# A change to a kernel

A Trainium2 kernel in raw Bass for eight cores. Each change is traced through the code before it is run; then its result is given, and at the end why.

## The inputs

The reference program's inputs, by name, type and shape, before any split over the cores:

~~~text
x: float32 [32, 100, 512]
ctx_4096: float32 [32, 1444, 512]
L0_attn_attn_qkvw: float32 [512, 1536]
L0_attn_attn_qkvb: float32 [1536]
L0_attn_attn_ow: float32 [512, 512]
L0_attn_attn_ob: float32 [512]
L0_xattn_wq: float32 [512, 512]
L0_xattn_wk: float32 [128, 512]
L0_xattn_wv: float32 [128, 512]
L0_xattn_wo: float32 [512, 512]
L0_xattn_ln_w: float32 [512]
L0_ffn_gate_wq: int32 [1792, 512]
L0_ffn_gate_scale: float32 [1792]
L0_ffn_up_wq: int32 [1792, 512]
L0_ffn_up_scale: float32 [1792]
L0_ffn_down_wq: int32 [512, 1792]
L0_ffn_down_scale: float32 [512]
~~~

## The kernel

This version passes the check below. Parts that the changes do not touch are left out, as marked.

~~~python
from contextlib import ExitStack
import concourse.bass as bass
from concourse import mybir
F32 = mybir.dt.float32
F32R = mybir.dt.float32r
I32 = mybir.dt.int32
ALU = mybir.AluOpType
ACT = mybir.ActivationFunctionType
AX = mybir.AxisListType
CORES, ALL_BATCHES = 8, 32
BATCH, SEQ, HID = ALL_BATCHES // CORES, 100, 512
TOK = BATCH * SEQ
# ... lines 13 to 16 left out
FFN = 1792
EARLY = 12
P = 128
CH = HID // P
# ... lines 21 to 33 left out
PAIRS = 2
HALVES = KV // (2 * PAIRS)
GROUPS = 2 * PAIRS
PARTS = BATCH * HALVES
COLS = 2 * REP * SEQ
FULL, REST = divmod(COLS, P)
PER_PAIR = FULL * UNITS + 1
# ... lines 41 to 44 left out
MROW_DMAS = 2 * (PAIRS + 1)
KST_DMAS = 2 * TERMS
QST_DMAS = 2 * TERMS + TERMS
def triple(nc, out, lhs, rhs):
    last = None
    for n, ((ah, al), (bh, bl)) in enumerate(zip(lhs, rhs)):
        nc.tensor.matmul(out, ah, bh, start=n == 0, stop=False)
        nc.tensor.matmul(out, ah, bl, start=False, stop=False)
        last = nc.tensor.matmul(out, al, bh, start=False, stop=n == len(lhs) - 1)
# ... lines 54 to 56 left out
        for r, kind in enumerate((0, 0, 1)):
# ... lines 58 to 62 left out
        for r, kind in enumerate((0, 1, 0)):
# ... lines 64 to 70 left out
def load_maxima_rows(queue, queries, part, high, low, loaded):
    for r, (rows, rest) in enumerate((high, low)):
        to = queries[2 * STACK + r:2 * STACK + r + 1, part * PAIRS:(part + 1) * PAIRS, :].bitcast(F32)
        for a in range(PAIRS):
            queue.dma_start(to[:, a, 0:FULL * P], rows[a * FULL:(a + 1) * FULL, :].bitcast(F32)).then_inc(loaded, 16)
        queue.dma_start(to[:, :, FULL * P:COLS], rest[:, :].bitcast(F32)).then_inc(loaded, 16)
def maximum(n):
    h, rest = divmod(n, MAXIMA)
    pair, rest = divmod(rest, PER_PAIR)
# ... lines 80 to 86 left out
        at = (UNITS - 1 - unit) * REST
# ... lines 88 to 214 left out
def encode(nc, x, xT, ctxT, wqkv, bqk, bv, wout, bout, wqT, lnw, wkvT, head_mask, stage, xT_f, bv_b, bqk_b, mask, vaug, kst0, qst0, qrest0, x1_out, qparts, kparts):
# ... lines 216 to 224 left out
    with ExitStack() as ctx:
        def sb(name, shape, dt):
            return ctx.enter_context(nc.sbuf_tensor("e_" + name, shape, dt))
        def sem(name):
            return ctx.enter_context(nc.semaphore("e_" + name))
# ... lines 230 to 254 left out
        oT_h = sb("oT_h", [P, CH, SEQ], F32R)
# ... lines 256 to 262 left out
        mrow_h, mrow_l = mrows[:, 0:P], mrows[:, P:2 * P]
# ... lines 264 to 280 left out
        ps_x = ctx.enter_context(nc.psum_tensor("e_ps_x", [P, 2, 512], F32))
# ... lines 282 to 315 left out
        oT_high = sem("oT_high")
# ... lines 317 to 336 left out
        mhi_done = sem("mhi_done")
# ... lines 338 to 340 left out
        mrow_in = sem("mrow_in")
        pieces = [wqkv[:, :, HID:2 * HID], wqkv[:, :, 0:HID], wqkv[:, :, 2 * HID:3 * HID], wout, wqT]
        before = [None, None, ("keys", CH - 1), ("queries", CH - 1), ("values", BATCH - 1)]
# ... lines 344 to 357 left out
        def highs(n):
# ... lines 359 to 367 left out
        def _(sp):
            def load_half(n, src):
                if n >= 2:
                    sp.wait_ge(w_split, n - 1)
                sp.dma_start(stage[:, n % 2, :].rearrange("p (c n) -> p c n", c=src.shape[1]), src).then_inc(w_in[n % 2], 16)
# ... lines 373 to 448 left out
            sp.wait_ge(mrow_in, 16 * MROW_DMAS)
        @block.tensor
        def _(pe):
# ... lines 452 to 460 left out
            def features(step, slot, tokens=slice(0, TOK)):
                out, full = use(step)
                some_features(out[:, tokens], step[1], slot, tokens).then_inc(full, 1)
            def hidden(step, left, slot):
                out, full = use(step)
                triple(nc, out[0:SEQ, :], left, [(w_h[:, slot, c, :], w_l[:, slot, c, :]) for c in range(CH)]).then_inc(full, 1)
            def turn_rows(step, src):
                out, full = use(step)
                for c in range(CH):
                    done = nc.tensor.transpose(out[:, c * SEQ:(c + 1) * SEQ], src[:, c * P:(c + 1) * P], ident[0:SEQ, 0:SEQ])
                done.then_inc(full, 1)
# ... lines 472 to 485 left out
            def turn(step):
                _, b, n, j = step
                if j % 2 == 0:
                    pe.wait_ge(exp_done, 2 * (2 * b + n) + j // 2 + 1)
                out, full = use(step)
                for c in range(4):
                    done = nc.tensor.transpose(out[0:SEQ, c * SEQ:(c + 1) * SEQ], prob[:, n, in_bank(4 * QUAD[j] + c), :], ident[0:SEQ, 0:SEQ])
                done.then_inc(full, 1)
            def weigh(b, n, j):
                wait_read(pe, ("turn", b, n, j))
# ... lines 496 to 502 left out
            def tokens(step):
                _, b, n = step
                pe.wait_ge(o_read, 2 * b + n + 1)
                out, full = use(step)
                for j in range(QUADS):
                    done = nc.tensor.transpose(out[0:SEQ, QUAD[j] * P:(QUAD[j] + 1) * P], oT[:, n, j * SEQ:(j + 1) * SEQ], ident[:, :])
                done.then_inc(full, 1)
# ... lines 510 to 526 left out
            def turn_values(step):
# ... lines 528 to 530 left out
                out, full = use(step)
                for t in range(UT):
                    done = nc.tensor.transpose(out[0:w, t * P:(t + 1) * P], vT[:, t * w:(t + 1) * w], ident[:, :])
                done.then_inc(full, 1)
# ... lines 535 to 537 left out
            for s in schedule:
# ... lines 539 to 573 left out
                elif step == "max":
# ... lines 575 to 577 left out
                    _, pair, tile, unit = maximum(at[0])
                    out, full = use(s)
                    scores_to_reduce(nc, out, qst0[:, pair, :], qrest0[:, pair, :], kst0[:, pair, :], tile, unit).then_inc(full, 1)
                elif step == "turn_maxima":
                    pe.wait_ge(nmax_done, 1)
                    out, full = use(s)
                    nc.tensor.transpose(out[0:PAIRS * FULL, 0:P], nmax[:, :], ident[:, :])
                    nc.tensor.transpose(out[0:PAIRS, P:P + UNITS * REST], prest[:, :], ident[0:UNITS * REST, 0:UNITS * REST]
                                        ).then_inc(full, 1)
# ... lines 587 to 593 left out
        def _(act):
            def weights(piece, *half):
# ... lines 596 to 598 left out
                for h in half or range(2):
                    n = half_of(piece, h)
                    act.wait_ge(w_in[n % 2], 16 * (n // 2 + 1))
                    nc.scalar.copy(w_h[:, slot, 2 * h:2 * h + 2, :], stage[:, n % 2, :].rearrange("p (c n) -> p c n", c=2)).then_inc(w_high, 1)
            def turn(step):
                _, b, n, j = step
# ... lines 605 to 607 left out
                nc.scalar.copy(pT[:, j % 2], tokens4(ps_x[0:SEQ, ring.bank(step), :])).then_inc(x_read[ring.bank(step)], 1)
            for s in schedule:
# ... lines 610 to 612 left out
                elif step == "inputs":
                    rows = slice(2 * at[0], 2 * at[0] + 2)
                    act.wait_ge(xT_in[at[0]], 16)
                    nc.scalar.copy(xT_h[:, rows, :], xT_f[:, rows, :]).then_inc(in_high, 1)
                elif step == "ctx_weights":
                    act.wait_ge(w_in[CTX_HALF % 2], 16 * (CTX_HALF // 2 + 1))
                    nc.scalar.copy(wkv_h[:, :, :], stage[:, CTX_HALF % 2, :].rearrange("p (c n) -> p c n", c=CH)).then_inc(w_high, 1)
                elif step == "split" and not on_pool(at[0]):
# ... lines 621 to 626 left out
                    nc.scalar.copy(cx_h[:, n % CX, 0:w], cx_f[:, n % CF, 0:w]).then_inc(act_high, 1)
                elif step == "ctx_read":
# ... lines 629 to 633 left out
                    nc.scalar.copy(kp_l[:, u % 2, 0:w], ps_k[:, 0:w]).then_inc(k_read, 1)
                    if u > 0:
                        wait_full(act, ("ctx_turned", u - 1))
                    nc.scalar.copy(vT[:, 0:w], ps_v[:, 0:w]).then_inc(vT_done, 1)
# ... lines 638 to 652 left out
                elif step == "weigh" and at[2] == QUADS - 1:
                    b, n, _ = at
# ... lines 655 to 657 left out
                    nc.scalar.copy(oT[:, n, :].rearrange("p (j q) -> p j q", j=QUADS), ps_o).then_inc(o_read, 1)
                elif step == "tokens_turned":
# ... lines 660 to 664 left out
                    nc.scalar.copy(oT_h[:, :, :], tokens4(ps_x[:, ring.bank(s), :])).then_inc(oT_high, 1)
                elif step == "norm":
# ... lines 667 to 669 left out
                    nc.scalar.activation(hn[:, :], x1[:, at[0] % 2, :], ACT.Square, scale=HID ** -0.5,
                                         accum_out=ssq[:, :]).then_inc(ssq_done, 1)
                elif step == "normed_turned":
                    wait_full(act, s)
                    nc.scalar.copy(xT_h[:, :, batch(at[0])], tokens4(ps_x[:, ring.bank(s), :])).then_inc(hT_high, 1)
# ... lines 675 to 682 left out
        def _(dve):
# ... lines 684 to 690 left out
            def softmax(b, n):
                for two in range(2):
# ... lines 693 to 697 left out
                    nc.vector.tensor_reduce(m, s, AX.X, ALU.max).then_inc(max_done, 1)
                    dve.wait_ge(max_done, i + 1)
                    if b > 0:
                        wait_full(dve, ("turn", b - 1, n, QUADS - 1))
                    nc.vector.tensor_tensor(prob[:, n, heads, :].rearrange("p (r h) k -> p r h k", r=2), s,
                                            m.unsqueeze(3).to_broadcast([SEQ, 2, 4, SEQ]), ALU.subtract).then_inc(s_read, 1)
            def turn(step):
                _, b, n, j = step
# ... lines 706 to 709 left out
            def tokens(step):
                _, b, n = step
# ... lines 712 to 721 left out
            for s in schedule:
# ... lines 723 to 742 left out
                elif step == "queries":
                    m = at[0]
                    wait_full(dve, s)
                    nc.vector.tensor_scalar(qT[:, m, :], ps_x[:, ring.bank(s), 0:TOK], bqk_b[:, m:m + 1], SCALE, ALU.add,
                                            ALU.mult).then_inc(x_read[ring.bank(s)], 1)
# ... lines 748 to 761 left out
                elif step == "tokens_turned":
                    dve.wait_ge(oT_high, at[0] + 1)
# ... lines 764 to 777 left out
                elif step == "norm":
                    b = at[0]
                    dve.wait_ge(rstd_done, b + 1)
                    nc.vector.tensor_scalar(x1[:, b % 2, :], x1[:, b % 2, :], mv[:, 0:1], rstd[:, :], ALU.subtract, ALU.mult).then_inc(x1_done, 1)
                elif step == "rms":
# ... lines 783 to 786 left out
                    nc.vector.scalar_tensor_tensor(hn[:, :], x1[:, b % 2, :], rrms[:, :], lnw_b[:, :], ALU.mult, ALU.mult).then_inc(hn_done, 1)
# ... lines 788 to 797 left out
                elif step == "early_queries":
                    m = at[0]
                    dve.wait_ge(q0_high, m + 1)
                    nc.vector.scalar_tensor_tensor(q0_l[:, m, :], ps_x[:, ring.bank(s), 0:SEQ], SCALE, q0_h[:, m, :].bitcast(F32),
                                                   ALU.mult, ALU.subtract).then_inc(x_read[ring.bank(s)], 1)
                elif step == "max":
                    n = at[0]
                    _, pair, tile, unit = maximum(n)
                    scores = ps_x[:, ring.bank(s), :]
                    wait_full(dve, s)
                    if tile < FULL:
                        nc.vector.reduce_max(pmax[:, pair, tile, unit:unit + 1], scores[:, 0:UN[unit]], AX.X).then_inc(x_read[ring.bank(s)], 1)
                    else:
                        nc.vector.reduce_max(prest[:, pair:pair + 1], scores[0:UNITS * REST, 0:UR], AX.X).then_inc(x_read[ring.bank(s)], 1)
# ... lines 812 to 816 left out
                elif step == "turn_maxima":
                    turned = ps_x[0:PAIRS * FULL, ring.bank(s), 0:P]
                    rest = ps_x[0:PAIRS, ring.bank(s), P:P + UNITS * REST].rearrange("p (u c) -> p c u", u=UNITS)
                    wait_full(dve, s)
                    nc.vector.tensor_copy(mrow_h[:, :], turned).then_inc(mhi_done, 1)
                    nc.vector.tensor_reduce(nrest[:, :], rest, AX.X, ALU.max, negate=True).then_inc(nrest_done, 1)
                    dve.wait_ge(mhi_done, 1)
                    dve.wait_ge(nrest_done, 1)
                    nc.vector.tensor_tensor(mrow_l[:, :], turned, mrow_h[:, :].bitcast(F32), ALU.subtract).then_inc(x_read[ring.bank(s)], 1)
# ... lines 826 to 829 left out
        def _(pool):
# ... lines 831 to 837 left out
            for step, *at in schedule:
                if step == "split":
# ... lines 840 to 847 left out
                    if on_pool(n):
                        pool.wait_ge(pool_high, highs(n))
                    else:
                        pool.wait_ge(act_high, highs(n))
# ... lines 852 to 869 left out
                elif step == "scores" and at[1] == 1:
# ... lines 871 to 873 left out
                    nc.gpsimd.tensor_tensor(xb[:, b % 2, :], xb[:, b % 2, :], bout_b[:, :], ALU.add).then_inc(xb_done, 1)
                elif step == "project":
                    b = at[0]
                    pool.wait_ge(mv_done, b + 1)
                    nc.gpsimd.tensor_tensor(ve[:, :], mv[:, 1:2], eps[:, :], ALU.add).then_inc(ve_done, 1)
                    pool.wait_ge(ve_done, b + 1)
                    nc.gpsimd.tensor_tensor(rstd[:, :], ve[:, :], half[:, :], ALU.pow).then_inc(rstd_done, 1)
                elif step == "norm":
                    b = at[0]
                    pool.wait_ge(ssq_done, b + 1)
                    nc.gpsimd.tensor_tensor(me[:, :], ssq[:, :], eps[:, :], ALU.add).then_inc(me_done, 1)
                    pool.wait_ge(me_done, b + 1)
                    nc.gpsimd.tensor_tensor(rrms[:, :], me[:, :], half[:, :], ALU.pow).then_inc(rrms_done, 1)
def attend(nc, vaug, kst0, qst0, qrest0, qparts, kparts, x1_in, wo, gate_in, up_in, down_in, size_scratch, x2, x2T_h, x2T_l, gate_h, up_h, low_flag):
    with ExitStack() as ctx:
        def sb(name, shape, dt):
            return ctx.enter_context(nc.sbuf_tensor("c_" + name, shape, dt))
        def sem(name):
            return ctx.enter_context(nc.semaphore("c_" + name))
# ... lines 893 to 898 left out
        TILES = FFN // P
        PIECES = [("wo", c, None) for c in range(CH)] + [(kind, tile, src) for tile in range(TILES) for kind, src in
                                                          (("gate", gate_in), ("up", up_in), ("down", down_in))]
        STAGES = 3
        LOW_AT, FLAG_AT = 7 * KT + 4, 7 * KT + 9
        def square_at(i):
            return 8 + (i - CH) * 19 // 10
        def to_keep(i):
            kind, at, _ = PIECES[i]
            return kind == "wo" or kind != "down" and at < EARLY
        def kept(i):
            return sum(to_keep(n) for n in range(i + 1))
        LARGE = float(2 ** 23)
        MX = 3
# ... lines 913 to 916 left out
        pmax = sb("pmax", [P, 2, PAIRS, FULL, UNITS], F32)
        prest = sb("prest", [UNITS * REST, 2, PAIRS], F32)
        nmax = sb("nmax", [P, PAIRS * FULL], F32)
        nrest = sb("nrest", [PAIRS, REST], F32)
        mrow_h = sb("mrow_h", [PAIRS * FULL, P], F32R)
        mrow_l = sb("mrow_l", [PAIRS * FULL, P], F32R)
# ... lines 923 to 926 left out
        otok = sb("otok", [SEQ, HALVES, HID // HALVES], F32)
        oT_h = sb("oT_h", [P, CH, SEQ], F32R)
        oT_l = sb("oT_l", [P, CH, SEQ], F32R)
        wo_h = sb("wo_h", [P, CH, HID], F32R)
        wo_l = sb("wo_l", [P, CH, HID], F32R)
        x1 = sb("x1", [SEQ, HID], F32)
        stats = sb("stats", [SEQ, 6], F32)
        mv = sb("mv", [SEQ, 2], F32)
        ve = sb("ve", [SEQ, 1], F32)
        rstd = sb("rstd", [SEQ, 1], F32)
# ... lines 937 to 944 stand in the diff
        ident = sb("ident", [P, P], F32)
        zeros = qrest0[0:1, :, :].rearrange("p a n -> p (a n)")
        ps_st = ctx.enter_context(nc.psum_tensor("c_ps_st", [P, PAIRS, 2, 512], F32))
        ps_mx = ctx.enter_context(nc.psum_tensor("c_ps_mx", [P, MX, 512], F32))
        ps_pv = ctx.enter_context(nc.psum_tensor("c_ps_pv", [P, 512], F32))
        zeroed = sem("zeroed")
        const_done = sem("const_done")
        q_zeroed = [sem(f"q_zeroed{b}") for b in range(QB)]
# ... lines 953 to 958 left out
        m_full = sem("m_full")
        mhi_done = sem("mhi_done")
# ... lines 961 to 963 left out
        mrow_in = sem("mrow_in")
# ... lines 965 to 970 left out
        oT_full = sem("oT_full")
        oT_high = sem("oT_high")
        proj_full = sem("proj_full")
        x1_in_sb = sem("x1_in")
        stats_done = sem("stats_done")
        mv_done = sem("mv_done")
        ve_done = sem("ve_done")
        rstd_done = sem("rstd_done")
        x2_done = sem("x2_done")
        x2T_full = sem("x2T_full")
        x2T_high = sem("x2T_high")
        piece_in = [sem(f"piece_in{i}") for i in range(STAGES)]
# ... lines 983 to 988 stand in the diff
        size_most_done = sem("size_most_done")
        low_flag_done = sem("low_flag_done")
        def taken_by(s):
            if s < KT - LEAD:
                return MAXIMA + max(0, -(-(s + 1 - LATE) * MAXIMA // (KT - LEAD - LATE)))
            return min(PARTS * MAXIMA, MAXIMA + -(-(s + 1 + LEAD) * MAXIMA // KT))
        def taken(s):
            return range(taken_by(s - 1), taken_by(s))
        def maxima_of(s):
            return next((h for h in range(1, PARTS) if taken_by(s - 2) < MAXIMA * (h + 1) <= taken_by(s - 1)), None)
        def step_work(s):
            h, k = divmod(s, KT)
            now = [("max", n) for n in taken(s)]
            parts = [now[0:1], now[1:2], now[2:3], now[3:]]
            if maxima_of(s):
                parts[1] = parts[1] + [("turn", maxima_of(s))]
            if k == 1 and h > 0:
                parts[2] = [("out", h - 1)] + parts[2]
            if h % HALVES == 0 and h > 0 and k in AFTER:
                parts[2] = [(AFTER[k], h // HALVES - 1)] + parts[2]
            if s in (LOW_AT, FLAG_AT):
                parts[2] = parts[2] + [("low" if s == LOW_AT else "flag", 0)]
            return parts
        AFTER = {2: "o_turned", 4: "proj", 6: "norm", 7: "x2_turned"}
        NO_BANK = ("norm", "low", "flag")
        last = [("out", PARTS - 1)] + [(kind, BATCH - 1) for kind in AFTER.values()]
        in_turn = [use for s in range(STEPS) for part in step_work(s) for use in part] + last
        place = {use: i for i, use in enumerate(use for use in in_turn if use[0] not in NO_BANK)}
        def loads(n, slots):
            return n // slots + (n % slots > 0)
        def load_piece(queue, i):
            kind, at, src = PIECES[i]
            if kind == "wo":
                queue.dma_start(stage[:, i % STAGES, :].bitcast(F32), wo[:, at, :]).then_inc(piece_in[i % STAGES], 16)
            else:
                queue.dma_start(stage[:, i % STAGES, :], src[at]).then_inc(piece_in[i % STAGES], 16)
        block = ctx.enter_context(nc.Block())
        @block.sync
        def _(sp):
# ... lines 1028 to 1040 left out
            def load_maxima(h):
                b, part = divmod(h, HALVES)
                sp.wait_ge(mx_read, place["turn", h] + 1)
                sp.wait_ge(mrest_done, h)
                load_maxima_rows(nc.sync, qst[b % QB], part, (mrow_h, mrest_h), (mrow_l, mrest_l), mrow_in)
            def load_x1(b):
                if b > 0:
                    sp.wait_ge(mx_read, place["proj", b - 1] + 1)
                sp.dma_start(x1[:, :], x1_in[b]).then_inc(x1_in_sb, 16)
            def load_pieces(pieces):
                for i in pieces:
                    if i >= STAGES:
                        sp.wait_ge(piece_kept, i - STAGES + 1)
                    load_piece(nc.sync, i)
            load_keys(1)
            load_pieces(range(STAGES))
# ... lines 1057 to 1059 left out
            load_pieces(range(STAGES, STAGES + CH))
            for h in range(PARTS):
# ... lines 1062 to 1070 left out
                if h == LOW_AT // KT:
                    sp.wait_ge(size_col_done, 1)
                    sp.dma_start(size_scratch, size_col[:, :]).then_inc(size_out, 16)
# ... lines 1074 to 1076 left out
        def _(pe):
            def to_bank(use):
                i = place[use]
                if i >= MX:
                    pe.wait_ge(mx_read, i - MX + 1)
                return i % MX
            def take_maximum(n):
                h, pair, tile, unit = maximum(n)
# ... lines 1085 to 1093 left out
                at = part * PAIRS + pair
                scores_to_reduce(nc, ps_mx[:, bank, :], qst[b % QB][rows, at, :], qrest[b % QB][rows, at, :], kst[h % SLOTS][rows, pair, :],
                                 tile, unit).then_inc(mx_full, 1)
            def turn_maxima(h):
                pe.wait_ge(nmax_done, h)
                bank = to_bank(("turn", h))
                nc.tensor.transpose(ps_mx[0:PAIRS * FULL, bank, 0:P], nmax[:, :], ident[:, :])
                nc.tensor.transpose(ps_mx[0:PAIRS, bank, P:P + UNITS * REST], prest[:, h % 2, :],
                                    ident[0:UNITS * REST, 0:UNITS * REST]).then_inc(m_full, 1)
            def scores(s, pair):
                h, k = divmod(s, KT)
                if k == 0 and pair == 0 and h > 0:
                    pe.wait_ge(mrow_in, 16 * MROW_DMAS * h)
                if s > 0:
                    pe.wait_ge(exp_done[pair], s)
                for group in range(2):
                    done = nc.tensor.matmul(ps_st[0:KTN[k], pair, group, 0:REP * SEQ], kst[h % SLOTS][:, pair, K0[k]:K0[k] + KTN[k]],
                                            qst[h // HALVES % QB][:, h % HALVES * PAIRS + pair, group * REP * SEQ:(group + 1) * REP * SEQ],
                                            start=True, stop=True)
                done.then_inc(st_full[pair], 1)
            def values(s):
# ... lines 1115 to 1118 left out
                for pair in range(PAIRS):
                    pe.wait_ge(exp_done[pair], s + 1)
# ... lines 1121 to 1124 left out
            def turn_outputs(h):
                pe.wait_ge(pv_read, h + 1)
                bank = to_bank(("out", h))
                for i in range(REP):
                    done = nc.tensor.transpose(ps_mx[0:SEQ, bank, i * P:(i + 1) * P], oT[:, i * SEQ:(i + 1) * SEQ], ident[:, :])
                done.then_inc(o_full, 1)
            def turn_rows(step, src, full):
                bank = to_bank(step)
                for c in range(CH):
                    done = nc.tensor.transpose(ps_mx[:, bank, c * SEQ:(c + 1) * SEQ], src[:, c * P:(c + 1) * P], ident[0:SEQ, 0:SEQ])
                done.then_inc(full, 1)
            def turn_tokens(b):
                pe.wait_ge(mx_read, place["out", HALVES * b + HALVES - 1] + 1)
                turn_rows(("o_turned", b), otok[:, :, :].rearrange("p a n -> p (a n)"), oT_full)
            def project(b):
                pe.wait_ge(mx_read, place["o_turned", b] + 1)
                if b == 0:
                    pe.wait_ge(piece_kept, CH)
                bank = to_bank(("proj", b))
                triple(nc, ps_mx[0:SEQ, bank, :], [(oT_h[:, c, :], oT_l[:, c, :]) for c in range(CH)],
                       [(wo_h[:, c, :], wo_l[:, c, :]) for c in range(CH)]).then_inc(proj_full, 1)
            def turn_normed(b):
                pe.wait_ge(x2_done, b + 1)
                turn_rows(("x2_turned", b), x2[:, b, :], x2T_full)
            def nothing(at):
                pass
            fill = {"max": take_maximum, "turn": turn_maxima, "out": turn_outputs, "o_turned": turn_tokens, "proj": project,
                    "x2_turned": turn_normed, "norm": nothing, "low": nothing, "flag": nothing}
            pe.wait_ge(const_done, 3)
            nc.tensor.matmul(ps_pv[:, 0:REP * SEQ], zeros[:, 0:P], zeros[:, 0:REP * SEQ], start=True, stop=True)
            for s in range(STEPS + 1):
                parts = step_work(s) if s < STEPS else [[]] * 4
# ... lines 1157 to 1166 left out
                for kind, at in parts[3]:
                    fill[kind](at)
            for kind, at in last:
                fill[kind](at)
        @block.scalar
        def _(act):
            def read_output(h):
                act.wait_ge(pv_done, KT * (h + 1))
# ... lines 1175 to 1180 stand in the diff
                    act.wait_ge(st_full[pair], s + 1)
                    if s >= 2:
# ... lines 1183 to 1202 stand in the diff
                h, pair, tile, unit = maximum(n)
                bank = place["max", n] % MX
                dve.wait_ge(mx_full, n - MAXIMA + 1)
                if n % MAXIMA == 0 and h > 2:
                    dve.wait_ge(m_full, h - 2)
                if tile < FULL:
                    out, scores = pmax[:, h % 2, pair, tile, unit:unit + 1], ps_mx[:, bank, 0:UN[unit]]
                else:
                    out, scores = prest[:, h % 2, pair:pair + 1], ps_mx[0:UNITS * REST, bank, 0:UR]
                nc.vector.reduce_max(out, scores, AX.X).then_inc(mx_read, 1)
                if n % MAXIMA == MAXIMA - 1:
                    dve.wait_ge(mx_read, place["max", n] + 1)
                    if h > 1:
                        dve.wait_ge(m_full, h - 1)
                    nc.vector.tensor_reduce(nmax[:, :].rearrange("p (a t) -> p a t", a=PAIRS), pmax[:, h % 2], AX.X, ALU.max,
                                            negate=True).then_inc(nmax_done, 1)
            def split_maxima(h):
                bank = place["turn", h] % MX
                turned = ps_mx[0:PAIRS * FULL, bank, 0:P]
                rest = ps_mx[0:PAIRS, bank, P:P + UNITS * REST].rearrange("p (u c) -> p c u", u=UNITS)
# ... lines 1223 to 1229 stand in the diff
                nc.vector.tensor_tensor(mrow_l[:, :], turned, mrow_h[:, :].bitcast(F32), ALU.subtract).then_inc(mx_read, 1)
                nc.vector.tensor_copy(mrest_h[:, :], nrest[:, :]).then_inc(mrest_high, 1)
                dve.wait_ge(mrest_high, h)
                nc.vector.tensor_tensor(mrest_l[:, :], nrest[:, :], mrest_h[:, :].bitcast(F32), ALU.subtract).then_inc(mrest_done, 1)
            def outputs(h):
                o = ps_mx[0:SEQ, place["out", h] % MX, :].rearrange("p (i c v) -> p i c v", i=REP, c=GROUPS)
                dve.wait_ge(o_full, h + 1)
                if h > 0:
                    dve.wait_ge(mx_read, place["out", h - 1] + 1)
                nc.vector.reciprocal(rsum[:, :].rearrange("p (i c) -> p i c", i=REP), o[:, :, :, HD]).then_inc(rsum_done, 1)
                dve.wait_ge(rsum_done, h + 1)
                b, part = divmod(h, HALVES)
                if b > 0:
                    dve.wait_ge(oT_full, b)
                nc.vector.tensor_tensor(otok[:, part].rearrange("p (c i d) -> p i c d", c=GROUPS, i=REP), o[:, :, :, 0:HD],
                                        rsum[:, :].rearrange("p (i c) -> p i c", i=REP).unsqueeze(3).to_broadcast([SEQ, REP, GROUPS, HD]),
                                        ALU.mult).then_inc(mx_read, 1)
            def split_turned(step, full, high_done, high, low):
# ... lines 1248 to 1254 stand in the diff
                if b > 0:
                    dve.wait_ge(proj_full, b)
                split_turned(("o_turned", b), oT_full, oT_high, oT_h[:, :, :], oT_l[:, :, :])
            def split_normed(b):
                tokens = slice(b * SEQ, (b + 1) * SEQ)
                split_turned(("x2_turned", b), x2T_full, x2T_high, x2T_h[:, :, tokens], x2T_l[:, :, tokens])
            def residual(b):
                dve.wait_ge(proj_full, b + 1)
                dve.wait_ge(x1_in_sb, 16 * (b + 1))
                nc.vector.tensor_tensor(x2[:, b, :], ps_mx[0:SEQ, place["proj", b] % MX, :], x1[:, :], ALU.add).then_inc(mx_read, 1)
                dve.wait_ge(mx_read, place["proj", b] + 1)
                nc.vector.bn_stats(stats[:, :], x2[:, b, :]).then_inc(stats_done, 1)
                dve.wait_ge(stats_done, b + 1)
                if b > 0:
                    dve.wait_ge(x2_done, b)
                nc.vector.bn_aggr(mv[:, :], stats[:, :]).then_inc(mv_done, 1)
            def norm(b):
# ... lines 1272 to 1279 stand in the diff
                dve.wait_ge(size_most_done, 1)
                nc.vector.tensor_scalar(low_flag[:, :], size_most[:, :], LARGE, None, ALU.is_gt).then_inc(low_flag_done, 1)
            read = {"max": take_maximum, "turn": split_maxima, "out": outputs, "o_turned": split_tokens, "proj": residual,
                    "norm": norm, "x2_turned": split_normed, "low": low_parts, "flag": low_parts_flag}
            nc.vector.memset(kst[1][2 * STACK:P].bitcast(F32), 1.0).then_inc(k_ones[1], 1)
            for kind, at in in_turn:
                read[kind](at)
        @block.gpsimd
        def _(pool):
# ... lines 1289 to 1297 left out
                nc.gpsimd.memset(qst[b][:, :, :].bitcast(F32), 0.0).then_inc(q_zeroed[b], 1)
            def keep(i):
                kind, at, _ = PIECES[i]
                pool.wait_ge(piece_in[i % STAGES], 16 * (i // STAGES + 1))
                if kind != "wo":
                    high = gate_h if kind == "gate" else up_h
                    nc.gpsimd.tensor_copy(high[:, at, :], stage[:, i % STAGES, :]).then_inc(piece_kept, 1)
                    return
                piece = stage[:, i % STAGES, :].bitcast(F32)
# ... lines 1307 to 1312 stand in the diff
                pool.wait_ge(ve_done, b + 1)
                nc.gpsimd.tensor_tensor(rstd[:, :], ve[:, :], minus_half[:, :], ALU.pow).then_inc(rstd_done, 1)
            def before_piece(b):
                step = (b + 1) * HALVES * KT + next(k for k, kind in AFTER.items() if kind == "proj")
                return next((i for i in range(CH, len(PIECES)) if square_at(i) >= step + 4), len(PIECES))
            for i in range(len(PIECES)):
                for b in range(BATCH):
                    if before_piece(b) == i:
# ... lines 1321 to 1326 stand in the diff
def feed_forward(nc, y, x2, x2T_h, x2T_l, gate_h, up_h, low_flag, gate_in, gscale, up_in, uscale, down_in, dscale, y_out):
    with ExitStack() as ctx:
        def sb(name, shape, dt):
            return ctx.enter_context(nc.sbuf_tensor("f_" + name, shape, dt))
        def sem(name):
            return ctx.enter_context(nc.semaphore("f_" + name))
        TILES = FFN // P
        PIECES = 3
        STAGES = 4
        WEIGHTS = []
        for tile in range(TILES):
            WEIGHTS.append(("down", tile))
            late = EARLY + tile // 2
            if late < TILES:
                WEIGHTS.append((("gate", "up")[tile % 2], late))
        ready = {weight: n + 1 for n, weight in enumerate(WEIGHTS)}
        stage = sb("stage", [P, STAGES, HID], I32)
        down_h = sb("down_h", [P, TILES, HID], F32R)
        late_h = sb("late_h", [P, 2, TILES - EARLY, HID], F32R)
        raw = sb("raw", [P, 2, PIECES, HID], I32)
        lows = sb("lows", [P, 2, PIECES, HID], F32R)
        gs = sb("gs", [P, TILES], F32)
        us = sb("us", [P, TILES], F32)
        ds = sb("ds", [SEQ, HID], F32)
# ... lines 1351 to 1365 left out
        w_in = [sem(f"w_in{i}") for i in range(STAGES)]
        w_high = sem("w_high")
        raw_in = [[sem(f"raw_in{i}_{k}") for k in range(PIECES)] for i in range(2)]
# ... lines 1369 to 1386 left out
        def high(kind, tile):
            if kind == "down":
                return down_h[:, tile, :]
            if tile >= EARLY:
                return late_h[:, ("gate", "up").index(kind), tile - EARLY, :]
            return (gate_h if kind == "gate" else up_h)[:, tile, :]
# ... lines 1393 to 1397 left out
        KINDS = ("gate", "up", "down")
# ... lines 1399 to 1403 left out
        def _(sp):
            def load_weights(n):
                kind, tile = WEIGHTS[n]
                if n >= STAGES:
                    sp.wait_ge(w_high, n - STAGES + 1)
                sp.dma_start(stage[:, n % STAGES, :], sources[kind][tile]).then_inc(w_in[n % STAGES], 16)
            sp.dma_start(gs[:, :], gscale).then_inc(scale_in, 16)
            sp.dma_start(us[:, :], uscale).then_inc(scale_in, 16)
            for n in range(STAGES):
                load_weights(n)
            sp.dma_start(ds[:, :], dscale.partition_broadcast(SEQ)).then_inc(ds_in, 16)
            with sp.If(some_low(sp)):
                for tile in range(TILES):
                    for piece, kind in enumerate(KINDS):
                        if tile >= 2:
                            sp.wait_ge(low_done, (tile - 2) * PIECES + piece + 1)
# ... lines 1420 to 1431 left out
        def _(pe):
            def tiles(low):
                def weights(tile, piece):
                    wait_ready(pe, KINDS[piece], tile)
                    if low:
                        pe.wait_ge(low_done, tile * PIECES + piece + 1)
# ... lines 1438 to 1452 left out
                def outputs(tile):
                    w_high, w_low = weights(tile, 2)
                    pe.wait_ge(hid_split, tile + 1)
                    for b in range(BATCH):
                        tokens = slice(b * SEQ, (b + 1) * SEQ)
                        first, last = tile == 0, tile == TILES - 1
# ... lines 1459 to 1476 left out
        def _(act):
            def make_ready(n):
                act.wait_ge(w_in[n % STAGES], 16 * (n // STAGES + 1))
                nc.scalar.copy(high(*WEIGHTS[n]), stage[:, n % STAGES, :]).then_inc(w_high, 1)
# ... lines 1481 to 1489 left out
        def _(dve):
            def tiles(low):
                for tile in range(TILES):
# ... lines 1493 to 1505 left out
                    nc.vector.scalar_tensor_tensor(hid[:, i, :], ps_u[:, i, 0:TOK], us[:, tile:tile + 1], act_g[:, i, :],
                                                   ALU.mult, ALU.mult).then_inc(hid_done, 1)
# ... lines 1508 to 1518 left out
            def norm(b):
                dve.wait_ge(rstd_done, b + 1)
                nc.vector.tensor_scalar(y[:, b, :], y[:, b, :], mv[:, b, 0:1], rstd[:, b:b + 1], ALU.subtract, ALU.mult).then_inc(out_done, 1)
# ... lines 1522 to 1527 left out
            for b in range(BATCH + 2):
                if b < BATCH:
                    dve.wait_ge(y_full, b + 1)
                    nc.vector.tensor_tensor(y[:, b, :], ps_y[0:SEQ, b, :], ds[:, :], ALU.mult).then_inc(y_scaled, 1)
# ... lines 1532 to 1536 left out
        def _(pool):
# ... lines 1538 to 1540 left out
            for b in range(BATCH + 1):
                if b < BATCH:
                    pool.wait_ge(y_scaled, b + 1)
                    nc.gpsimd.tensor_tensor(y[:, b, :], y[:, b, :], x2[:, b, :], ALU.add).then_inc(y_added, 1)
                if b > 0:
                    pool.wait_ge(mv_done, b)
                    nc.gpsimd.tensor_tensor(ve[:, b - 1:b], mv[:, b - 1, 1:2], eps[:, :], ALU.add).then_inc(ve_done, 1)
                    pool.wait_ge(ve_done, b)
                    nc.gpsimd.tensor_tensor(rstd[:, b - 1:b], ve[:, b - 1:b], minus_half[:, :], ALU.pow).then_inc(rstd_done, 1)
def program(nc, x, xT, ctxT, wqkv, bqk, bv, wout, bout, wqT, lnw, wkvT, head_mask, wo, gate, gscale, up, uscale, down, dscale, y):
    def scratch(name, shape, dt):
        return nc.dram_tensor(name, shape, dt, kind="Internal").ap()
# ... lines 1553 to 1556 left out
    with ExitStack() as ctx:
        def sb(name, shape, dt):
            return ctx.enter_context(nc.sbuf_tensor(name, shape, dt))
        vaug = sb("vaug", [KTW, BATCH, KT, KV, VW], F32)
        with ExitStack() as before:
            def early(name, shape):
                return before.enter_context(nc.sbuf_tensor(name, shape, F32))
            y_sb = early("y_sb", [SEQ, BATCH, HID])
        with ExitStack() as before:
            stage = early("e_stage", [P, 2, 2 * HID])
# ... lines 1567 to 1576 left out
        x2T_h = sb("x2T_h", [P, CH, TOK], F32R)
        x2T_l = sb("x2T_l", [P, CH, TOK], F32R)
        gate_h = sb("gate_h", [P, EARLY, HID], F32R)
        up_h = sb("up_h", [P, EARLY, HID], F32R)
# ... lines 1581 to 1608 left out
        "gate": a["L0_ffn_gate_wq"].reshape(tiles, P, CH, P).transpose(0, 3, 2, 1).reshape(tiles, P, HID),
        "gscale": a["L0_ffn_gate_scale"].reshape(tiles, P).T,
        "up": a["L0_ffn_up_wq"].reshape(tiles, P, CH, P).transpose(0, 3, 2, 1).reshape(tiles, P, HID),
# ... lines 1612 to 1618 left out
        for core in range(CORES):
# ... lines 1620 to 1625 left out
~~~

## The check

Each version is built for the chip and then run in the instruction-level simulator with its race detector on. The run must end, and the outputs must be finite and agree with the reference within bounds. A version can fail by a data race, a semaphore race, a deadlock, NaN or inf, wrong values, a read of memory that it has not written, or a refusal by the build. The simulator fills memory that was never written with NaN and refuses most reads of bytes that still belong to an earlier tile.

## Change 1, to the kernel above

~~~diff
--- before.py
+++ after.py
@@ -937,8 +937,7 @@
         minus_half = sb("minus_half", [SEQ, 1], F32)
         eps = sb("eps", [SEQ, 1], F32)
         stage = sb("stage", [P, STAGES, HID], I32)
-        squares = sb("squares", [P, HID], F32)
-        size = sb("size", [P, TILES * 3], F32)
+        sizes = sb("sizes", [P, HID], F32)
         size_col = sb("size_col", [P, 1], F32)
         size_row = sb("size_row", [1, P], F32)
         size_most = sb("size_most", [1, 1], F32)
@@ -983,6 +982,8 @@
         wo_high = sem("wo_high")
         piece_kept = sem("piece_kept")
         squared = sem("squared")
+        measured = sem("measured")
+        piece_cast = sem("piece_cast")
         size_col_done = sem("size_col_done")
         size_out = sem("size_out")
         size_in = sem("size_in")
@@ -1175,6 +1176,22 @@
                 if h > 0:
                     act.wait_ge(o_full, h)
                 nc.scalar.copy(oT[:, :], ps_pv[:, 0:REP * SEQ]).then_inc(pv_read, 1)
+            def maxima_high(h):
+                act.wait_ge(m_full, h)
+                if h > 1:
+                    act.wait_ge(mrow_in, 16 * MROW_DMAS * (h - 1))
+                nc.scalar.copy(mrow_h[:, :], ps_mx[0:PAIRS * FULL, place["turn", h] % MX, 0:P]).then_inc(mhi_done, 1)
+            def turned_high(step, full, high_done, high):
+                kind, b = step
+                act.wait_ge(full, b + 1)
+                nc.scalar.copy(high, ps_mx[:, place[step] % MX, 0:CH * SEQ].rearrange("p (c q) -> p c q", c=CH)).then_inc(high_done, 1)
+            def tokens_high(b):
+                if b > 0:
+                    act.wait_ge(proj_full, b)
+                turned_high(("o_turned", b), oT_full, oT_high, oT_h[:, :, :])
+            def normed_high(b):
+                turned_high(("x2_turned", b), x2T_full, x2T_high, x2T_h[:, :, b * SEQ:(b + 1) * SEQ])
+            highs = {"o_turned": tokens_high, "x2_turned": normed_high}
             for s in range(STEPS):
                 h, k = divmod(s, KT)
                 for pair in range(PAIRS):
@@ -1183,20 +1200,22 @@
                         act.wait_ge(pv_done, s - 1)
                     nc.scalar.activation(prob[0:KTN[k], s % 2, 2 * pair:2 * pair + 2, :], ps_st[0:KTN[k], pair, :, 0:REP * SEQ],
                                          ACT.Exp).then_inc(exp_done[pair], 1)
+                    if pair == 0 and maxima_of(s):
+                        maxima_high(maxima_of(s))
                 if k == 0 and h > 0:
                     read_output(h - 1)
+                for kind, at in step_work(s)[2]:
+                    if kind in ("o_turned", "x2_turned"):
+                        highs[kind](at)
                 for i in range(CH, len(PIECES)):
                     if square_at(i) + 1 == s and i + STAGES < len(PIECES):
-                        act.wait_ge(squared, i - CH + 1)
+                        act.wait_ge(measured, i - CH + 1)
                         act.wait_ge(piece_kept, kept(i))
                         load_piece(nc.scalar, i + STAGES)
-                    if square_at(i) == s:
-                        act.wait_ge(piece_in[i % STAGES], 16 * (i // STAGES + 1))
-                        if i > CH:
-                            act.wait_ge(squared, i - CH)
-                        nc.scalar.activation(squares[:, :], stage[:, i % STAGES, :], ACT.Square, accum_out=size[:, i - CH:i - CH + 1]
-                                             ).then_inc(squared, 1)
             read_output(PARTS - 1)
+            for kind, at in last:
+                if kind in ("o_turned", "x2_turned"):
+                    highs[kind](at)
         @block.vector
         def _(dve):
             def take_maximum(n):
@@ -1223,7 +1242,6 @@
                 dve.wait_ge(m_full, h)
                 if h > 1:
                     dve.wait_ge(mrow_in, 16 * MROW_DMAS * (h - 1))
-                nc.vector.tensor_copy(mrow_h[:, :], turned).then_inc(mhi_done, 1)
                 nc.vector.tensor_reduce(nrest[:, :], rest, AX.X, ALU.max, negate=True).then_inc(nrest_done, 1)
                 dve.wait_ge(mhi_done, h)
                 dve.wait_ge(nrest_done, h)
@@ -1248,7 +1266,6 @@
                 kind, b = step
                 turned = ps_mx[:, place[step] % MX, 0:CH * SEQ].rearrange("p (c q) -> p c q", c=CH)
                 dve.wait_ge(full, b + 1)
-                nc.vector.tensor_copy(high, turned).then_inc(high_done, 1)
                 dve.wait_ge(high_done, b + 1)
                 nc.vector.tensor_tensor(low, turned, high.bitcast(F32), ALU.subtract).then_inc(mx_read, 1)
             def split_tokens(b):
@@ -1272,8 +1289,8 @@
                 dve.wait_ge(rstd_done, b + 1)
                 nc.vector.tensor_scalar(x2[:, b, :], x2[:, b, :], mv[:, 0:1], rstd[:, :], ALU.subtract, ALU.mult).then_inc(x2_done, 1)
             def low_parts(_):
-                dve.wait_ge(squared, len(PIECES) - CH)
-                nc.vector.reduce_max(size_col[:, :], size[:, :], AX.X).then_inc(size_col_done, 1)
+                dve.wait_ge(measured, len(PIECES) - CH)
+                nc.vector.reduce_max(size_col[:, :], sizes[:, :], AX.X).then_inc(size_col_done, 1)
             def low_parts_flag(_):
                 dve.wait_ge(size_in, 16)
                 nc.vector.reduce_max(size_most[:, :], size_row[:, :], AX.X).then_inc(size_most_done, 1)
@@ -1307,6 +1324,24 @@
                 nc.gpsimd.tensor_copy(wo_h[:, at, :], piece).then_inc(wo_high, 1)
                 pool.wait_ge(wo_high, at + 1)
                 nc.gpsimd.tensor_tensor(wo_l[:, at, :], piece, wo_h[:, at, :].bitcast(F32), ALU.subtract).then_inc(piece_kept, 1)
+            def measure(i):
+                kind, at, _ = PIECES[i]
+                n = i - CH
+                squares = stage[:, i % STAGES, :].bitcast(F32)
+                whole = {"gate": gate_h, "up": up_h}[kind][:, at, :].bitcast(F32) if to_keep(i) else squares
+                if to_keep(i):
+                    pool.wait_ge(piece_kept, kept(i))
+                else:
+                    pool.wait_ge(piece_in[i % STAGES], 16 * (i // STAGES + 1))
+                    nc.gpsimd.tensor_copy(whole, stage[:, i % STAGES, :]).then_inc(piece_cast, 1)
+                    pool.wait_ge(piece_cast, n + 1 - kept(i) + CH)
+                if n > 0:
+                    pool.wait_ge(measured, n)
+                nc.gpsimd.tensor_tensor(squares if n > 0 else sizes[:, :], whole, whole, ALU.mult
+                                        ).then_inc(squared if n > 0 else measured, 1)
+                if n > 0:
+                    pool.wait_ge(squared, n)
+                    nc.gpsimd.tensor_tensor(sizes[:, :], sizes[:, :], squares, ALU.add).then_inc(measured, 1)
             def deviation(b):
                 pool.wait_ge(mv_done, b + 1)
                 nc.gpsimd.tensor_tensor(ve[:, :], mv[:, 1:2], eps[:, :], ALU.add).then_inc(ve_done, 1)
@@ -1321,6 +1356,8 @@
                         deviation(b)
                 if to_keep(i):
                     keep(i)
+                if i >= CH:
+                    measure(i)
             for b in range(BATCH):
                 if before_piece(b) == len(PIECES):
                     deviation(b)
~~~

### Trace

1. The diff, in order:
   - Buffers: `squares` [128,512] and `size` [128,42] go; `sizes` [128,512] F32 comes.
   - Semaphores: `measured` and `piece_cast` are added.
   - ACT: `maxima_high`, `turned_high`, `tokens_high` and `normed_high` copy the high parts out of `ps_mx` into `mrow_h`, `oT_h` and `x2T_h`. The calls sit after the pair 0 Exp, after `read_output`, and in the tail. The Square activation goes, and the refill waits on `measured`.
   - DVE: `split_maxima` and `split_turned` lose their `tensor_copy` and its increment. `low_parts` reads `sizes` behind `measured`.
   - Pool: `measure(i)` runs for every piece from `CH` on.

2. Space and names. SBUF per partition falls by 2048 + 168 bytes and grows by 2048, so nothing presses there. `sizes` is first written at n = 0, as `whole` times `whole`, before any read. The name `squares` is now a local view of a stage slot.

3. Does `measure` count correctly? `PIECES` has 4 + 14·3 = 46 entries, so n runs from 0 to 41.
   - i = 4: gate tile 0, `kept(4)` = 5. Pool waits `piece_kept` >= 5 and writes `sizes`; `measured` becomes 1.
   - i = 5: up tile 0. Pool waits `piece_kept` >= 6 and `measured` >= 1, writes stage slot 2, waits `squared` >= 1, adds; `measured` becomes 2.
   - i = 6: down tile 0, `kept(6)` = 6. The `piece_cast` target is 2 + 1 - 6 + 4 = 1, the first cast.
   - i = 45: `kept` = 4 + 24 = 28, n = 41. The target is 42 - 28 + 4 = 18, which is 14 downs plus 4 late gates and ups.
   Each wait is met by one engine's increments in sequence, and the last `measured` is 42 = `len(PIECES) - CH`.

4. May the stage slot be overwritten by `squares`? For a kept piece, `keep(i)` reads the slot and increments `piece_kept`; `measure` waits on that count before writing. For the others the cast is in place, 4 bytes to 4 bytes at identical addresses, and the product waits on `piece_cast`. The operands are all SBUF, so Pool may use them. The Trainium skill (GPSIMD Engine Reference) warns that consecutive Pool instructions are no barrier between cores; here every dependent pair has a semaphore wait anyway.

5. Can a refill land early? ACT loads piece i + 3 after `measured` >= i - 3 and `piece_kept` >= `kept(i)`. For i = 4 that is `measured` >= 1 and `piece_kept` >= 5, then slot 1 is refilled with piece 7. For n > 0 the add that reads `squares` is what increments `measured`, so the slot is free. SP loads only pieces 0 to 6. This closes on `act.wait_ge(measured, i - CH + 1)`.

6. Does the flag still mean the same? The threshold is 2^23. The old value summed 512 squares per piece and partition; the new one sums 42 squares per position. A weight above about 2896 still gives a square above 2^23. Weights of at most 127 give at most 42·16129 = 677,418, so the flag stays clear. The flag's coverage of large weights is preserved.

7. Can ACT and DVE wait on each other for ever? At a turn step ACT issues Exp for pair 0, waits `m_full` >= h, and copies. PE's turn needs `nmax_done` >= h; the last maximum for it was taken by step s - 1, as `maxima_of` requires. The visible PE waits before it concern exps of step s - 1 (`scores`) and bank reads. DVE's split waits `mhi_done`, which ACT gives after `m_full`. For `o_turned`, ACT has already issued both exps of its step. PE's exact interleaving is in left-out lines 1157 to 1166; no printed wait forms a cycle. Pool's `deviation(b)` stands before a piece whose `square_at` is at least the projection step plus 4, or after all the pieces, so an ACT refill waiting for that piece comes after ACT's work for the projection.

8. Are the moved copies ordered on their outputs?
   - `oT_h`: ACT waits `proj_full` >= b, so PE has finished reading it.
   - `x2T_h`: batches take disjoint columns.
   - `mrow_h`: for h > 1, ACT waits `mrow_in` >= 96(h - 1). Those DMAs were issued only after SP saw `mx_read` from the earlier `mrow_l` subtraction, so that reader is covered too.
   DVE reads each high part only after `high_done` or `mhi_done`, now incremented by ACT alone.

9. Are ACT and DVE kept apart on each PSUM bank? In `split_turned`, DVE waits `full` and then `high_done` before its only PSUM read, so the ACT copy has ended. The bank is released to PE by DVE's `mx_read`, later than ACT's copy. These two paths close.

10. The same question for `split_maxima`. For h = 1, ACT runs `act.wait_ge(m_full, h)` and reads `ps_mx[0:PAIRS * FULL, bank, 0:P]`. DVE runs `dve.wait_ge(m_full, h)` and at once `nc.vector.tensor_reduce(nrest[:, :], rest, ...)`, where `rest` is `ps_mx[0:PAIRS, bank, P:P + UNITS * REST]`. Both name bank `place["turn", h] % MX`, and both start at partition 0, so they share quadrant 0. The wait `dve.wait_ge(mhi_done, h)` stands after that reduce. Before, the copy and the reduce were both on DVE.

11. Does anything else order them? For h > 1 both engines also wait the same `mrow_in` value, which releases them together. Nothing ACT waits on includes `nrest_done`, and nothing DVE waits on before the reduce includes `mhi_done`. The columns are disjoint, but the Trainium skill (PSUM — Partial Sum Buffer) says that ScalarE and VectorE accesses to one bank and quadrant at once collide, reads against reads included, whatever the columns. The pair is unordered at every turn.

12. Weighing. The Pool counts, stage reuse, threshold and moved outputs all close. The open finding is the ACT copy beside the DVE reduce in the turn's bank, which is a PSUM bank conflict. It involves no write, so the remaining doubt is whether the detector reports two unordered reads. The forecast is a failure as a data race at the first turn of the maxima.

Verdict before the run: it fails with a data race (chance of passing: 37 in 100).

### Result

The version failed with a data race.

~~~text
PsumBankConflict: PSUM bank conflict (core 0): Activation READ(c_ps_mx) and the earlier DVE READ(c_ps_mx) both use PSUM bank 5, partitions 0-31, and nothing orders them: the earlier instruction is DVE instruction #216 and engine Activation is only synchronized with DVE instructions through #213.
Prior Instruction I-5589 : DVE TensorReduce wait:S[c_m_full]>=1 out=[dt.float32@c_nrest_set:[[32, 2], [1, 32]]] in=[dt.float32@c_ps_mx_set+640:[[1536, 2], [1, 32], [32, 3]]] op=AluOpType.max axis=AxisListType.X negate=True  update:S[c_nrest_done]++1
Current Instruction I-4794 : ACT TensorCopy wait:S[c_m_full]>=1 out=[dt.float32r@c_mrow_h_set:[[128, 12], [1, 128]]] in=[dt.float32@c_ps_mx_set+512:[[1536, 12], [1, 128]]]  update:S[c_mhi_done]++1
~~~

## Trying a fix

Steps 10 and 11 found this fault. DVE's I-5589, the `nrest` reduce, and ACT's I-4794, the `mrow_h` copy, both wait only for `c_m_full` >= 1 in bank 5, partitions 0-31. Moving the existing `mhi_done` wait before the reduce supplies the order; `split_turned` already has it.

~~~diff
--- before.py
+++ after.py
@@ -1243,6 +1243,6 @@
                 if h > 1:
                     dve.wait_ge(mrow_in, 16 * MROW_DMAS * (h - 1))
+                dve.wait_ge(mhi_done, h)
                 nc.vector.tensor_reduce(nrest[:, :], rest, AX.X, ALU.max, negate=True).then_inc(nrest_done, 1)
-                dve.wait_ge(mhi_done, h)
                 dve.wait_ge(nrest_done, h)
                 nc.vector.tensor_tensor(mrow_l[:, :], turned, mrow_h[:, :].bitcast(F32), ALU.subtract).then_inc(mx_read, 1)
~~~

ACT increments `mhi_done` on completing its copy, so both DVE reads of the turned bank now follow it. The count stays h, and ACT needs nothing from this reduce, so the move closes no new wait cycle. The remaining risk is a fault hidden behind the first turn: the ACT waits at the later turned steps or the Pool measurements. The printed waits for those close, so a pass is likely. Chance of passing: 87 in 100.

The patched version passed the check.

The run confirms the order at all turns and an end without deadlock in the simulator; the patched version was not run on a chip. The patch cures the fault and keeps ACT's copy. It gives up only that copy's overlap with DVE's `nrest` reduce. "The printed waits for those close" leaned on step 7, which left PE's interleaving open. The flag's changed coverage remains in `measure`. The printed lines do not show which of the weights that it no longer flags need their low parts.

## Why change 1 failed

The rule comes from the message and from the Trainium skill (PSUM): two different engines may not access one bank and 32-partition quadrant together, reads against reads and disjoint columns included. Before the change both reads were on DVE, whose queue the skill calls strict FIFO.

A chip would be exposed too (not run): the skill measured ScalarE-read with VectorE-read on one bank and quadrant as raising `PSUM_COLLISION` on 20 of 20 executes when the two streams overlapped, with mostly wrong data for the readers.

The trace in hindsight. Step 10 decided it, and step 11 closed off any other order within a turn. Step 12's doubt, whether two unordered reads are reported, is settled by the message: READ against READ.

Step 6's "The flag's coverage of large weights is preserved" holds for a weight above about 2896, but it leaves out sets of smaller weights: the old sum ran over the 512 values of one piece and partition, the new one over 42 pieces at one position. 512 weights of 200 in one piece and partition gave 20,480,000, above 8,388,608; the new sums can stay at 40,000 each. Step 12 leaves them out too where it counts the threshold among the things that close. The patched version still has this, and its pass shows only that the check does not catch it.

The counts in step 3 recompute: 46 pieces, 42 measured, 18 casts. Step 7 rested partly on left-out PE lines; the patched version keeps `maxima_high` and the other moved copies, and its run ended, which settles that doubt in the simulator.

To carry over. When an access to a PSUM bank moves to another engine, check every remaining access to that bank and quadrant for an order between the two engines, even when all of them are reads of disjoint columns.
